# A change to a kernel

A Trainium2 kernel in Tile for eight cores. Each change is traced through the code before it is run; then its result is given, and at the end why.

## The inputs

From the reference program:

~~~python
kernel_name = 'mk_conv_preact_d2_conv_nchw512_9f81dd'
~~~

The reference program's inputs, by name, type and shape, before any split over the cores:

~~~text
x: bfloat16 [8, 512, 64, 64]
L0_conv_Wq: bfloat16 [512, 512]
L0_conv_bq: bfloat16 [512]
L0_conv_Wk: bfloat16 [512, 512]
L0_conv_bk: bfloat16 [512]
L0_conv_Wv: bfloat16 [512, 512]
L0_conv_bv: bfloat16 [512]
L1_conv_norm_g: bfloat16 [512]
L1_conv_norm_b: bfloat16 [512]
L1_conv_in_proj_w: bfloat16 [512, 128]
L1_conv_conv_w: bfloat16 [256, 4]
L1_conv_conv_b: bfloat16 [256]
L1_conv_x_proj_w: bfloat16 [40, 256]
L1_conv_dt_proj_w: bfloat16 [256, 8]
L1_conv_dt_proj_b: bfloat16 [256]
L1_conv_A_log: bfloat16 [256, 16]
L1_conv_D_param: bfloat16 [256]
L1_conv_out_proj_w: bfloat16 [128, 256]
L1_conv_proj_w: bfloat16 [512, 512]
L1_conv_proj_b: bfloat16 [512]
L1_conv_skip_scale: bfloat16 [1]
~~~

## The kernel

This version passes the check below.

~~~python
from contextlib import ExitStack
import concourse.bass as bass
import concourse.tile as tile
from concourse import mybir
from concourse.libnrt import PhysicalAddress, get_dma_mask_from_physical
from concourse.replica_groups import logical_to_physical_core_id
F = mybir.ActivationFunctionType
ALU = mybir.AluOpType
AX = mybir.AxisListType
f32 = mybir.dt.float32
bf = mybir.dt.bfloat16
ET = mybir.EngineType
N_CORES = 8
C = 512
NC4 = 4
L = 4096
TM = 1024
TB = [512, 1024, 1024, 1024, 512]
NBLK = len(TB)
T0 = [sum(TB[:i]) for i in range(NBLK)]
DH = 2
S = 16
CS = [2, 4, 6, 12]
NCS = len(CS)
GROUPS = [list(range(N_CORES))]
def input_shard_spec():
    return {"x": (("core_a", "core_b", "hbm"), None, None, None)}
def kernel(tc: tile.TileContext, ins: dict, outs: list) -> None:
    nc = tc.nc
    out = outs[0]
    with ExitStack() as ctx:
        ctx.enter_context(nc.allow_low_precision(reason="bf16 operands, fp32 accumulation"))
        ctx.enter_context(nc.allow_non_contiguous_dma(reason="small parameter columns"))
        _body(nc, tc, ins, out, ctx)
def _body(nc, tc, ins, out, ctx):
    const = ctx.enter_context(tc.tile_pool(name="const", bufs=1))
    dram = ctx.enter_context(tc.tile_pool(name="dram", bufs=1, space=bass.MemoryType.DRAM))
    psm = ctx.enter_context(tc.tile_pool(name="psm", bufs=2, space=bass.MemoryType.PSUM))
    every = [
        dram.tile([N_CORES, 128, NC4 * TB[b]], bf, name=f"every{b}", tag=f"every{b}") for b in range(NBLK)
    ]
    cc = ctx.enter_context(
        tc.collective(replica_groups=GROUPS, shared_outs=[e[:] for e in every], sems=NBLK + 1, alternate_barrier_sems=True)
    )
    ctx.enter_context(tc.manual_schedule())
    def P1(shape, dt, name):
        return const.tile(shape, dt, name=name, tag=name)
    def misc():
        return psm.tile([128, 512], f32, name="m", tag="m")
    pro = ctx.enter_context(ExitStack())
    prs = pro.enter_context(tc.tile_pool(name="pro", bufs=1))
    prp = pro.enter_context(tc.tile_pool(name="prp", bufs=1, space=bass.MemoryType.PSUM))
    def Q(shape, dt, name):
        return prs.tile(shape, dt, name=name, tag=name)
    x_sb = Q([128, NC4, L], bf, "x_sb")
    x0 = P1([128, NC4, TB[0]], bf, "x0")
    xin = ins["x"].rearrange("o (c p) h w -> p (o c) (h w)", p=128)
    for c in range(NC4):
        nc.sync.dma_start(out=x_sb[:, c], in_=xin[:, c])
    pid = nc.sync.partition_id()
    wq = Q([128, 4, 512], bf, "wq")
    wk = Q([128, 4, 512], bf, "wk")
    wv = Q([128, 4, 512], bf, "wv")
    pw = Q([128, 4, 512], bf, "pw")
    ipw = Q([128, 4, 128], bf, "ipw")
    for t_, k_ in ((wq, "L0_conv_Wq"), (wk, "L0_conv_Wk"), (wv, "L0_conv_Wv")):
        nc.sync.dma_start(out=t_[:], in_=ins[k_].rearrange("(n p) k -> p n k", p=128))
    bq_b = P1([128, 4], bf, "bq_b")
    nc.sync.dma_start(out=bq_b[:], in_=ins["L0_conv_bq"].rearrange("(n p) -> p n", p=128))
    nc.sync.dma_start(out=ipw[:], in_=ins["L1_conv_in_proj_w"].rearrange("(n p) k -> p n k", p=128))
    xpw = Q([40, 256], bf, "xpw")
    nc.sync.dma_start(out=xpw[:], in_=ins["L1_conv_x_proj_w"][:, :])
    dpw = Q([128, 2, 8], bf, "dpw")
    nc.sync.dma_start(out=dpw[:], in_=ins["L1_conv_dt_proj_w"].rearrange("(n p) k -> p n k", p=128))
    opw = Q([128, 256], bf, "opw")
    nc.sync.dma_start(out=opw[:], in_=ins["L1_conv_out_proj_w"][:, :])
    ident = P1([128, 128], bf, "ident")
    nc.gpsimd.memset(ident[:], 0.0)
    nc.gpsimd.affine_select(
        out=ident[:], in_=ident[:], compare_op=ALU.not_equal, fill=1.0,
        base=0, pattern=[[-1, 128]], channel_multiplier=1,
    )
    grp = P1([128, 128], f32, "grp")
    nc.gpsimd.memset(grp[:], 1.0 / (16.0 * L))
    g3 = grp[:].rearrange("p (a b) -> p a b", b=16)
    nc.gpsimd.affine_select(
        out=g3, in_=g3, compare_op=ALU.is_ge, fill=0.0,
        base=0, pattern=[[-16, 8], [0, 16]], channel_multiplier=1,
    )
    nc.gpsimd.affine_select(
        out=g3, in_=g3, compare_op=ALU.is_ge, fill=0.0,
        base=15, pattern=[[16, 8], [0, 16]], channel_multiplier=-1,
    )
    ones_c = P1([128, 128], bf, "ones_c")
    nc.vector.memset(ones_c[:], 1.0 / C)
    dummy = P1([128, 1], f32, "dummy")
    nc.vector.memset(dummy[:], 1.0)
    ztile = Q([128, 1024], bf, "ztile")
    nc.gpsimd.memset(ztile[:], 0.0)
    def col(name, n, src):
        raw = P1([128, n], bf, name + "_r")
        nc.sync.dma_start(out=raw[:], in_=src.rearrange("(n p) -> p n", p=128))
        o = P1([128, n], f32, name)
        return o, raw
    cols = {}
    for nm, n, k_ in (
        ("bv16", 4, "L0_conv_bv"), ("norm_g", 4, "L1_conv_norm_g"), ("norm_b", 4, "L1_conv_norm_b"),
        ("conv_b", 2, "L1_conv_conv_b"), ("dt_b", 2, "L1_conv_dt_proj_b"), ("dparam", 2, "L1_conv_D_param"),
        ("proj_b", 4, "L1_conv_proj_b"),
    ):
        cols[nm] = col(nm, n, ins[k_])
    conv_wr = P1([128, 2, 4], bf, "conv_wr")
    nc.sync.dma_start(out=conv_wr[:], in_=ins["L1_conv_conv_w"].rearrange("(n p) k -> p n k", p=128))
    alog = P1([128, 2, S], bf, "alog")
    nc.sync.dma_start(out=alog[:], in_=ins["L1_conv_A_log"].rearrange("(n p) k -> p n k", p=128))
    skip_r = P1([128, 1], bf, "skip_r")
    nc.sync.dma_start(out=skip_r[:], in_=ins["L1_conv_skip_scale"].rearrange("(a b) -> a b", b=1).broadcast_to([128, 1]))
    g_row = Q([128, 512], bf, "g_row")
    nc.sync.dma_start(out=g_row[:], in_=ins["L1_conv_norm_g"].rearrange("(a b) -> a b", a=1).broadcast_to([128, 512]))
    b_row = Q([128, 512], bf, "b_row")
    nc.sync.dma_start(out=b_row[:], in_=ins["L1_conv_norm_b"].rearrange("(a b) -> a b", a=1).broadcast_to([128, 512]))
    nc.sync.dma_start(out=pw[:], in_=ins["L1_conv_proj_w"].rearrange("(n p) k -> p n k", p=128))
    nc.sync.dma_start(out=x0[:], in_=xin[:, :, 0 : TB[0]])
    dgb = []
    for i in range(2):
        d = dram.tile([4, 128, 128 * S], bf, name=f"dgb{i}", tag=f"dgb{i}")
        for tt in range(4):
            nc.sync.dma_start(
                out=d[tt].rearrange("p (a f) -> p a f", a=2), in_=ztile[:].unsqueeze(1).broadcast_to([128, 2, 1024])
            )
        dgb.append(d)
    norm_g, norm_b, conv_b, dt_b, dparam, proj_b, bv16 = (
        cols[k_][0] for k_ in ("norm_g", "norm_b", "conv_b", "dt_b", "dparam", "proj_b", "bv16")
    )
    conv_w = P1([128, 2, 4], f32, "conv_w")
    skip_f = P1([128, 1], f32, "skip_f")
    A_neg = P1([128, 2, S], f32, "A_neg")
    skI = P1([128, 128], bf, "skI")
    dI = P1([128, 2, 128], bf, "dI")
    w_xi = P1([128, 4, 2, 128], bf, "w_xi")
    w_z = P1([128, 2, 128], bf, "w_z")
    w_xpA = P1([128, 2, 24], bf, "w_xpA")
    w_xpB = P1([128, 2, S + NCS], bf, "w_xpB")
    w_dt = P1([8, 256], bf, "w_dt")
    w_o = P1([128, 2, 128], bf, "w_o")
    w_p = P1([128, 4, 512], bf, "w_p")
    bias_o = P1([128, 4], f32, "bias_o")
    o_bf = P1([128, 4, 256], bf, "o_bf")
    r2 = P1([128, 4], f32, "r2")
    q2 = P1([128, 4], f32, "q2")
    nc.gpsimd.tensor_scalar(bv16[:], cols["bv16"][1][:], 16.0, None, ALU.mult)
    for nm in ("norm_g", "norm_b", "conv_b", "dt_b", "dparam", "proj_b"):
        nc.gpsimd.tensor_copy(cols[nm][0][:], cols[nm][1][:])
    nc.gpsimd.tensor_copy(conv_w[:], conv_wr[:])
    nc.gpsimd.tensor_copy(skip_f[:], skip_r[:])
    wc = Q([128, 4, 2, 128], bf, "wc")
    for k in range(4):
        for h in range(2):
            nc.gpsimd.tensor_scalar(wc[:, k, h], ipw[:, h], conv_w[:, h, k : k + 1], None, ALU.mult)
    nc.gpsimd.tensor_scalar(skI[:], ident[:], skip_f[:, 0:1], None, ALU.mult)
    for h in range(2):
        nc.gpsimd.tensor_scalar(dI[:, h], ident[:], dparam[:, h : h + 1], None, ALU.mult)
    pg = Q([128, 4, 512], bf, "pg")
    jb = Q([128, 4, 512], bf, "jb")
    rs = Q([128, 4], f32, "rs")
    bo = Q([128, 4], f32, "bo")
    def wtp(dst, src, rows, eng):
        ps = prp.tile([128, 1024], bf, name="wt", tag="wt", bufs=2)
        w = src[0].shape[0]
        for i, s_ in enumerate(src):
            nc.tensor.transpose(ps[:rows, i * w : (i + 1) * w], s_, ident[:w, :w])
        p = ps[:rows, : len(src) * w]
        if eng == "a":
            nc.scalar.copy(dst, p)
        else:
            nc.vector.tensor_copy(dst, p)
    xs16 = Q([128, 4, 256], f32, "xs16")
    st = Q([128, 4, 2], f32, "st")
    sqj = Q([128, L], bf, "sqj")
    xavp = [prp.tile([128, 2, 256], f32, name=f"xav{i}", tag=f"xav{i}", bufs=1) for i in range(2)]
    xsp = prp.tile([128, 2, 256], f32, name="xsp", tag="xsp", bufs=1)
    def xav_mm(c):
        v = x_sb[:, c].rearrange("p (a i w j) -> p a i w j", a=16, i=4, w=16)
        o = xavp[c // 2][:, c % 2].rearrange("p (a w) -> p a w", w=16)
        for i in range(4):
            for j in range(4):
                nc.tensor.matmul(o, ident[:], v[:, :, i, :, j], start=(i == 0 and j == 0), stop=(i == 3 and j == 3))
    def xs_mm(c):
        v = x_sb[:, c].rearrange("p (n k) -> p n k", k=16)
        for k in range(16):
            nc.tensor.matmul(xsp[:, c - 2], ident[:], v[:, :, k], start=(k == 0), stop=(k == 15))
    st3 = Q([128, 2], f32, "st3")
    HL = L // 2
    for c in range(3):
        nc.scalar.activation(sqj[:], x_sb[:, c], F.Square, accum_out=st[:, c, 1:2])
    nc.scalar.activation(sqj[:, :HL], x_sb[:, 3, :HL], F.Square, accum_out=st3[:, 0:1])
    for c in range(2):
        nc.vector.tensor_reduce(xs16[:, c], x_sb[:, c].rearrange("p (n k) -> p n k", k=16), AX.X, ALU.add)
    nc.vector.tensor_reduce(st[:, 0:2, 0], xs16[:, 0:2], AX.X, ALU.add)
    sqk = Q([128, HL], bf, "sqk")
    nc.vector.scalar_tensor_tensor(sqk[:], x_sb[:, 3, HL:], 1.0, x_sb[:, 3, HL:], ALU.mult, ALU.mult, accum_out=st3[:, 1:2])
    nc.vector.tensor_tensor(st[:, 3, 1:2], st3[:, 0:1], st3[:, 1:2], ALU.add)
    xav_mm(0)
    xav_mm(1)
    xav_mm(2)
    xs_mm(2)
    xs_mm(3)
    xav_mm(3)
    for c in (2, 3):
        nc.scalar.activation(xs16[:, c], xsp[:, c - 2], F.Copy, accum_out=st[:, c, 0:1])
    nc.scalar.activation(dummy[:], dummy[:], F.Abs_reciprocal_sqrt)
    def group_norm_coeffs(stats, r, q, nm):
        ps = misc()
        nc.tensor.matmul(ps[:, 0:8], grp[:], stats[:].rearrange("p c k -> p (c k)"), start=True, stop=True)
        mv = Q([128, 4, 2], f32, "mv" + nm)
        nc.vector.tensor_copy(mv[:].rearrange("p c k -> p (c k)"), ps[:, 0:8])
        va = Q([128, 4], f32, "va" + nm)
        nc.vector.tensor_tensor(va[:], mv[:, :, 0], mv[:, :, 0], ALU.mult)
        nc.vector.tensor_tensor(va[:], mv[:, :, 1], va[:], ALU.subtract)
        nc.vector.tensor_scalar(va[:], va[:], 0.0, 1e-5, ALU.max, ALU.add)
        nc.scalar.activation(r[:], va[:], F.Abs_reciprocal_sqrt)
        nc.vector.scalar_tensor_tensor(q[:], mv[:, :, 0], -1.0, r[:], ALU.mult, ALU.mult)
    r1 = Q([128, 4], f32, "r1")
    q1 = Q([128, 4], f32, "q1")
    group_norm_coeffs(st, r1, q1, "1")
    r1a = Q([128, 4], f32, "r1a")
    nc.vector.tensor_scalar(r1a[:], r1[:], 1.0 / 16.0, None, ALU.mult)
    q1b = Q([128, 4], f32, "q1b")
    nc.vector.tensor_scalar(q1b[:], q1[:], 16.0, None, ALU.mult)
    G = Q([128, 4, 512], bf, "G")
    for ci in range(4):
        ps = misc()
        for oi in range(4):
            nc.tensor.matmul(ps[:], wq[:, oi, ci * 128 : (ci + 1) * 128], wk[:, oi], start=(oi == 0), stop=(oi == 3))
        nc.scalar.copy(G[:, ci], ps[:])
    wkb = Q([128, 4], f32, "wkb")
    ps = misc()
    for ci in range(4):
        for oi in range(4):
            nc.tensor.matmul(ps[:, ci : ci + 1], wk[:, oi, ci * 128 : (ci + 1) * 128], bq_b[:, oi : oi + 1], start=(oi == 0), stop=(oi == 3))
    nc.scalar.copy(wkb[:], ps[:, 0:4])
    xa = Q([128, 4, 256], bf, "xa")
    xv = Q([128, 4, 256], bf, "xv")
    for c in range(NC4):
        nc.vector.tensor_scalar(xa[:, c], xavp[c // 2][:, c % 2], r1a[:, c : c + 1], q1[:, c : c + 1], ALU.mult, ALU.add)
    RT = Q([128, 4, 256], bf, "RT")
    for ci in range(4):
        ps = misc()
        for cj in range(4):
            nc.tensor.matmul(ps[:, :256], G[:, cj, ci * 128 : (ci + 1) * 128], xa[:, cj], start=(cj == 0), stop=(cj == 3))
        nc.scalar.activation(RT[:, ci], ps[:, :256], F.Identity, bias=wkb[:, ci : ci + 1])
    for c in range(NC4):
        nc.vector.tensor_scalar(xv[:, c], xs16[:, c], r1[:, c : c + 1], q1b[:, c : c + 1], ALU.mult, ALU.add)
    wvT = Q([128, 4, 512], bf, "wvT")
    for j in range(4):
        wtp(wvT[:, j], [wv[:, i, j * 128 : (j + 1) * 128] for i in range(4)], 128, "v")
    for oi in range(4):
        nc.vector.scalar_tensor_tensor(pg[:, oi], pw[:, oi], 1.0, g_row[:], ALU.mult, ALU.mult, accum_out=rs[:, oi : oi + 1])
    V = Q([128, 2, 512], bf, "V")
    AT = Q([128, 2, 256], bf, "AT")
    Ab = Q([128, 2, 256], bf, "Ab")
    isq = float(C) ** -0.5
    nc.scalar.activation(dummy[:], dummy[:], F.Exp)
    scp, mxs, es, sms = [], [], [], []
    for n in range(2):
        ps = misc()
        for ci in range(4):
            nc.tensor.matmul(ps[:, :256], RT[:, ci, n * 128 : (n + 1) * 128], xa[:, ci], start=(ci == 0), stop=(ci == 3))
        scp.append(ps)
    for n in range(2):
        mx = Q([128, 1], f32, f"mx{n}")
        nc.vector.tensor_reduce(mx[:], scp[n][:, :256], AX.X, ALU.max)
        nc.vector.tensor_scalar(mx[:], mx[:], -isq, None, ALU.mult)
        e = Q([128, 256], f32, f"e{n}")
        sm = Q([128, 1], f32, f"sm{n}")
        nc.scalar.activation(e[:], scp[n][:, :256], F.Exp, bias=mx[:, 0:1], scale=isq, accum_out=sm[:, 0:1])
        es.append(e)
        sms.append(sm)
    for n in range(2):
        nc.vector.reciprocal(sms[n][:], sms[n][:])
        nc.vector.tensor_scalar(Ab[:, n], es[n][:], sms[n][:, 0:1], None, ALU.mult)
    for oi in range(4):
        nc.vector.scalar_tensor_tensor(jb[:, oi], pw[:, oi], 1.0, b_row[:], ALU.mult, ALU.mult, accum_out=bo[:, oi : oi + 1])
    nc.vector.tensor_tensor(bias_o[:], bo[:], proj_b[:], ALU.add)
    nc.scalar.activation(A_neg[:], alog[:], F.Exp)
    nc.gpsimd.tensor_scalar(A_neg[:], A_neg[:], -1.0, None, ALU.mult)
    nc.scalar.activation(dummy[:], dummy[:], F.Abs_reciprocal_sqrt)
    for m in range(2):
        ps = prp.tile([128, 512], f32, name="wt", tag="wt", bufs=2)
        for ci in range(4):
            nc.tensor.matmul(ps[:], xv[:, ci, m * 128 : (m + 1) * 128], wvT[:, ci], start=(ci == 0), stop=(ci == 3))
        nc.scalar.copy(V[:, m], ps[:])
    for k in range(4):
        wtp(w_xi[:, k].rearrange("p h e -> p (h e)"), [wc[:, k, h] for h in range(2)], 128, "v")
    for m in range(2):
        wtp(AT[:, m], [Ab[:, n, m * 128 : (m + 1) * 128] for n in range(2)], 128, "v" if m else "a")
    st2 = Q([128, 4, 2], f32, "st2")
    so = Q([128, 4], f32, "so")
    so2 = Q([128, 4], f32, "so2")
    w1 = Q([128, 4, 256], f32, "w1")
    xs2 = Q([128, 4, 256], f32, "xs2")
    nc.vector.tensor_scalar(xs2[:], xs16[:], 2.0, None, ALU.mult)
    wtp(w_z[:].rearrange("p h e -> p (h e)"), [ipw[:, 2 + h] for h in range(2)], 128, "v")
    for h in range(2):
        ps = prp.tile([128, 1024], bf, name="wt", tag="wt", bufs=2)
        nc.tensor.transpose(ps[:, :40], xpw[:, h * 128 : (h + 1) * 128], ident[:40, :40])
        nc.vector.tensor_copy(w_xpA[:, h, 0:8], ps[:, 0:8])
        nc.vector.tensor_copy(w_xpB[:, h, 0:S], ps[:, 8:24])
        for i, s_ in enumerate(CS):
            nc.vector.tensor_copy(w_xpB[:, h, S + i : S + i + 1], ps[:, 24 + s_ : 25 + s_])
        nc.vector.tensor_copy(w_xpA[:, h, 8:24], ps[:, 24:40])
    wtp(w_dt[:], [dpw[:, h] for h in range(2)], 8, "v")
    wtp(w_o[:].rearrange("p h e -> p (h e)"), [opw[:, h * 128 : (h + 1) * 128] for h in range(2)], 128, "v")
    nc.vector.tensor_scalar(rs[:], rs[:], 1.0 / C, None, ALU.mult)
    for oi in range(4):
        nc.vector.tensor_scalar(pg[:, oi], pg[:, oi], rs[:, oi : oi + 1], None, ALU.subtract)
    for co in range(4):
        ps = misc()
        for m in range(2):
            nc.tensor.matmul(ps[:, :256], V[:, m, co * 128 : (co + 1) * 128], AT[:, m], start=(m == 0), stop=(m == 1))
        nc.scalar.activation(o_bf[:, co], ps[:, :256], F.Identity, bias=bv16[:, co : co + 1], accum_out=so[:, co : co + 1])
        nc.vector.scalar_tensor_tensor(w1[:, co], o_bf[:, co], 16.0, xs2[:, co], ALU.mult, ALU.add)
        nc.vector.scalar_tensor_tensor(w1[:, co], w1[:, co], 1.0, o_bf[:, co], ALU.mult, ALU.mult, accum_out=so2[:, co : co + 1])
    nc.vector.scalar_tensor_tensor(st2[:, :, 0], so[:], 16.0, st[:, :, 0], ALU.mult, ALU.add)
    nc.vector.tensor_tensor(st2[:, :, 1], st[:, :, 1], so2[:], ALU.add)
    group_norm_coeffs(st2, r2, q2, "2")
    for j in range(4):
        wtp(w_p[:, j], [pg[:, i, j * 128 : (j + 1) * 128] for i in range(4)], 128, "v")
    pro.close()
    _main(nc, tc, ctx, out, dict(locals()))
class _Act:
    FREE = (F.Identity, F.Copy, F.Square)
    def __init__(self, nc):
        self.nc, self.t, self.table = nc, 0.0, None
    def cost(self, out, func):
        n = 1
        for s_ in out.shape[1:]:
            n *= s_
        c = 0.19 + n * 0.00084
        if func not in self.FREE and func != self.table:
            c += 1.28
        return c
    def activation(self, out, in_, func, **kw):
        self.t += self.cost(out, func)
        if func not in self.FREE:
            self.table = func
        return self.nc.scalar.activation(out, in_, func, **kw)
    def copy(self, out, in_):
        self.t += self.cost(out, F.Copy)
        return self.nc.scalar.copy(out, in_)
def _main(nc, tc, ctx, out, g):
    sc = _Act(nc)
    x0, xin, ident, ones_c, dummy = g["x0"], g["xin"], g["ident"], g["ones_c"], g["dummy"]
    norm_g, norm_b, conv_b, dt_b = g["norm_g"], g["norm_b"], g["conv_b"], g["dt_b"]
    A_neg, skI, dI = g["A_neg"], g["skI"], g["dI"]
    w_xi, w_z, w_xpA, w_xpB, w_dt, w_o, w_p = (g[k] for k in ("w_xi", "w_z", "w_xpA", "w_xpB", "w_dt", "w_o", "w_p"))
    bias_o, o_bf, r2, q2, psm, const = (g[k] for k in ("bias_o", "o_bf", "r2", "q2", "psm", "const"))
    every, cc, pid, dgb = g["every"], g["cc"], g["pid"], g["dgb"]
    NK = NBLK * NC4
    UN = DH * S
    NU = NK * UN
    DA_BUFS = 6
    Y_LAG = 4
    CB_AHEAD = 3
    work = ctx.enter_context(tc.tile_pool(name="work", bufs=2))
    psu = ctx.enter_context(tc.tile_pool(name="psu", bufs=2, space=bass.MemoryType.PSUM))
    psy = ctx.enter_context(tc.tile_pool(name="psy", bufs=1, space=bass.MemoryType.PSUM))
    drs = ctx.enter_context(tc.tile_pool(name="drs", bufs=2, space=bass.MemoryType.DRAM))
    def misc():
        return psm.tile([128, 512], f32, name="m", tag="m")
    def miscb():
        return psm.tile([128, 1024], bf, name="mb", tag="m")
    def W(shape, dt, tag, bufs=2):
        return work.tile(shape, dt, name=tag, tag=tag, bufs=bufs)
    hstate = const.tile([128, NC4 * UN], bf, name="hstate", tag="hstate")
    dga, dgc = [], []
    ztile = W([128, TM], bf, "z", 6)
    nc.gpsimd.memset(ztile[:], 0.0)
    def dga_init():
        for i in range(2):
            d = g["dram"].tile([8, 128, 64 * S], bf, name=f"dga{i}", tag=f"dga{i}")
            for q in range(2):
                nc.sync.dma_start(
                    out=d[q * 4 : q * 4 + 4].rearrange("t p f -> p t f"), in_=ztile[:].unsqueeze(1).broadcast_to([128, 4, TM])
                )
            dga.append(d)
            e = g["dram"].tile([8, 128, 64 * NCS], bf, name=f"dgc{i}", tag=f"dgc{i}")
            nc.sync.dma_start(
                out=e[:].rearrange("t p f -> p t f"), in_=ztile[:, : 64 * NCS].unsqueeze(1).broadcast_to([128, 8, 64 * NCS])
            )
            dgc.append(e)
    dga_init()
    HS = [slice(j * 512, (j + 1) * 512) for j in range(2)]
    hooks = {}
    def at(n, f, *a):
        hooks.setdefault(n, []).append((f, a))
    def run_now(seq):
        for _, f, a in sorted(seq, key=lambda e: e[0]):
            f(*a)
    xn_t, st, ymt = {}, {}, {}
    soft = set()
    def stats_tasks(src, TL, need_mu, base, t_sq, add, first=False):
        nj = TL // 512
        b = {}
        def sq(j):
            s = W([128, NC4, 512], bf, "t4", 1)
            if first:
                for c in range(NC4):
                    nc.vector.tensor_tensor(s[:, c], src()[:, c, HS[j]], src()[:, c, HS[j]], ALU.mult)
            else:
                sc.activation(s[:], src()[:, :, HS[j]], F.Square)
            b["sq"] = s
        def pm(j):
            p = misc()
            for c in range(NC4):
                nc.tensor.matmul(p[:], ones_c[:], src()[:, c, HS[j]], start=(c == 0), stop=(c == 3))
            b["pm"] = p
        def m2(j):
            if j == 0:
                b["va"] = W([128, TM], f32, "va", 1)
                b["rstd"] = W([128, TM], bf, "rstd", 1)
                if need_mu:
                    b["mu"] = W([128, TM], bf, "mu", 1)
            sc.activation(b["va"][:, HS[j]], b["pm"][:], F.Square)
            if need_mu:
                sc.copy(b["mu"][:, HS[j]], b["pm"][:])
        def pq(j):
            p = misc()
            for c in range(NC4):
                nc.tensor.matmul(p[:], ones_c[:], b["sq"][:, c], start=(c == 0), stop=(c == 3))
            b["pq"] = p
        def va(j):
            v = b["va"][:, HS[j]]
            nc.vector.tensor_tensor(v, b["pq"][:], v, ALU.subtract)
            if j == nj - 1:
                v = b["va"][:, :TL]
                nc.vector.tensor_scalar(v, v, 0.0, 1e-5, ALU.max, ALU.add)
        def rsq():
            sc.activation(b["rstd"][:, :TL], b["va"][:, :TL], F.Abs_reciprocal_sqrt)
            if first:
                sc.activation(dummy[:], dummy[:], F.Silu)
        for j in range(nj):
            add(base + 2 * j, sq, j)
            add(base + 2 * j, pm, j)
            add(base + 2 * j + 1, m2, j)
            add(base + 2 * j + 1, pq, j)
            add(base + 2 * j + 2, va, j)
        add(max(t_sq, base + 2 * nj + 1), rsq)
        return b
    def ln_in_tasks(blk, t_h, t_st, t_sq, t_nm, add, add_rest=None):
        t0, TL = T0[blk], TB[blk]
        nj = TL // 512
        box = {}
        def xload():
            box["x"] = W([128, NC4, TL], bf, "xr", 1)
            nc.sync.dma_start(out=box["x"][:], in_=xin[:, :, t0 : t0 + TL])
        if blk == 0:
            box["x"] = x0
        else:
            add(t_h - 4, xload)
        def hp(c, j):
            if "hb" not in box:
                box["hb"] = W([128, NC4, TL], bf, "hb", 1)
            ps = misc()
            a = t0 + j * 512
            nc.tensor.matmul(ps[:], ident[:], box["x"][:, c, HS[j]], start=True, stop=False)
            ob = o_bf[:, c, a // 16 : a // 16 + 32].unsqueeze(2).broadcast_to([128, 32, 16])
            nc.tensor.matmul(ps[:].rearrange("p (a b) -> p a b", b=16), ident[:], ob, start=False, stop=True)
            box[c, j] = ps
        def ha(c, j):
            sc.activation(box["hb"][:, c, HS[j]], box.pop((c, j))[:], F.Identity, bias=q2[:, c : c + 1], scale=r2[:, c : c + 1])
        for c in range(NC4):
            for j in range(nj):
                add(t_h + c, hp, c, j)
            for j in range(nj):
                add(t_h + c + 1, ha, c, j)
        b = stats_tasks(lambda: box["hb"], TL, True, t_st, t_sq, add, add_rest is not None)
        def norm(c):
            xn = W([128, 3 + TM], bf, "xn", 6)
            if blk == 0:
                nc.vector.memset(xn[:, 0:3], 0.0)
            else:
                pT = TB[blk - 1]
                nc.vector.tensor_copy(xn[:, 0:3], xn_t[blk - 1, c][:, pT : pT + 3])
            d = box["hb"][:, c]
            nc.vector.tensor_tensor(d, d, b["mu"][:, :TL], ALU.subtract)
            nc.vector.tensor_tensor(d, d, b["rstd"][:, :TL], ALU.mult)
            xn_t[blk, c] = xn
        def xna(c):
            sc.activation(xn_t[blk, c][:, 3 : 3 + TL], box["hb"][:, c], F.Identity, bias=norm_b[:, c : c + 1], scale=norm_g[:, c : c + 1])
        for c in range(NC4):
            ad, t = (add, t_nm) if c == 0 or add_rest is None else (add_rest, 0)
            ad(t + c, norm, c)
            ad(t + c + 1, xna, c)
    def stage_a_tasks(k, w, add):
        blk, c = divmod(k, NC4)
        cur = TB[(k - 1) // NC4] if k else 512
        TL = TB[blk]
        nj = TL // 512
        wide = TL == 512
        NT = 4 if wide else 8
        dg = (dgb if wide else dga)[k % 2]
        d = {}
        st[k] = d
        ps_ = {}
        def alloc():
            d["xc"] = W([128, DH, TL], bf, "xc")
            d["zs"] = W([128, DH, TL], bf, "zs")
            d["dt"] = W([128, DH, TL], bf, "dt")
            d["dtxT"] = W([128, NT, 256], bf, "dtxT")
            d["diag"] = W([128, NT, 128 if wide else 64, S], bf, "diag")
            if not wide:
                d["dgC"] = W([128, NT, 64, NCS], bf, "dgC")
            d["cd"] = drs.tile([S, TL], bf, name="cd", tag="cd", bufs=2)
            d["xn"] = xn_t[blk, c]
        def s1p(h, j, z):
            ps = misc()
            xn = d["xn"]
            if z:
                nc.tensor.matmul(ps[:], w_z[:, h], xn[:, 3 + j * 512 : 515 + j * 512], start=True, stop=True)
            else:
                for tap in range(4):
                    nc.tensor.matmul(ps[:], w_xi[:, tap, h], xn[:, tap + j * 512 : tap + j * 512 + 512], start=(tap == 0), stop=(tap == 3))
            ps_[h, j, z] = ps
        def s1a(h, j, z):
            ps = ps_.pop((h, j, z))
            if z:
                sc.activation(d["zs"][:, h, HS[j]], ps[:], F.Silu)
            else:
                sc.activation(d["xc"][:, h, HS[j]], ps[:], F.Silu, bias=conv_b[:, h : h + 1])
        order = [(h, j, zz) for j in range(nj) for h in range(DH) for zz in range(2)]
        if k == 0:
            order = [(h, 0, zz) for zz in range(2) for h in range(DH)]
        no = len(order)
        add(w, alloc)
        add(w, s1p, *order[0])
        add(w, s1p, *order[1])
        nw = no // 2
        if k == 0:
            add(w + 1, s1a, *order[0])
            add(w + 1, s1a, *order[1])
            add(w + 1.6, s1p, *order[2])
            add(w + 1.7, s1p, *order[3])
            add(w + 1.8, s1a, *order[2])
            add(w + 2, s1a, *order[3])
        else:
            for i, o in enumerate(order):
                add(w + 1 + i // 2, s1a, *o)
                if i + 2 < no:
                    add(w + 1 + i // 2, s1p, *order[i + 2])
        def rp(j):
            if j == 0:
                d["rows"] = W([24, TL], bf, "rows", 1)
            ps = misc()
            for h in range(DH):
                nc.tensor.matmul(ps[:24], w_xpA[:, h], d["xc"][:, h, HS[j]], start=(h == 0), stop=(h == 1))
            ps_["r", j] = ps
        def ra(j):
            sc.copy(d["rows"][:, HS[j]], ps_.pop(("r", j))[:24])
        def cdd():
            nc.sync.dma_start(out=d["cd"][:], in_=d["rows"][8:24])
        def bp():
            ps = misc()
            SW = S if wide else S + NCS
            for tt in range(NT):
                for q in range(1 if wide else 2):
                    if wide:
                        sl, o = slice(tt * 128, tt * 128 + 128), ps[:, tt * SW : (tt + 1) * SW]
                    else:
                        sl, o = slice(q * 512 + tt * 64, q * 512 + tt * 64 + 64), ps[q * 64 : q * 64 + 64, tt * SW : (tt + 1) * SW]
                    for h in range(DH):
                        nc.tensor.matmul(o, d["xc"][:, h, sl], w_xpB[:, h, 0:SW], start=(h == 0), stop=(h == 1))
            ps_["b"] = ps
        def ba():
            SW = S if wide else S + NCS
            d["bT"] = W([128, NT, SW], bf, "bT", 1)
            sc.copy(d["bT"][:].rearrange("p t s -> p (t s)"), ps_.pop("b")[:, : NT * SW])
        def dgw():
            P = 128 if wide else 64
            for q in range(128 // P):
                v = dg[:, q * P : (q + 1) * P, 0:S]
                ap = [list(a) for a in v.ap]
                dst = bass.AP(v.tensor, v.offset, [[P * S + S, P], ap[0], [1, S]])
                nc.sync.dma_start(out=dst, in_=d["bT"][q * P : (q + 1) * P, :, 0:S])
                if not wide:
                    v = dgc[k % 2][:, q * P : (q + 1) * P, 0:NCS]
                    ap = [list(a) for a in v.ap]
                    dst = bass.AP(v.tensor, v.offset, [[P * NCS + NCS, P], ap[0], [1, NCS]])
                    nc.sync.dma_start(out=dst, in_=d["bT"][q * P : (q + 1) * P, :, S:])
        def dgcr():
            nc.sync.dma_start(
                out=d["dgC"][:].rearrange("p t i s -> p t (i s)"), in_=dgc[k % 2][:].rearrange("t p f -> p t f")
            )
        def dgr(tt):
            nc.sync.dma_start(out=d["diag"][:, tt], in_=dg[tt].rearrange("p (i s) -> p i s", s=S))
        def dgx(tt, eng):
            eng.tensor_tensor(
                d["diag"][:, tt], ident[:].unsqueeze(2).broadcast_to([128, 128, S]),
                d["bT"][:, tt].unsqueeze(1).broadcast_to([128, 128, S]), ALU.mult,
            )
        w2 = w + nw + 1
        if k == 0:
            w2 = w + 1.5
            add(w2, rp, 0)
            add(w2 + 0.15, ra, 0)
            add(w2 + 0.4, bp)
            add(w2 + 0.6, ba)
            add(w2 + 0.6, cdd)
            add(w2 + 0.6, dgw)
            add(w2 + 2.1, dgx, 2, nc.gpsimd)
            add(w2 + 2.1, dgx, 0, nc.vector)
            add(w2 + 2.2, dgr, 3)
        else:
            for j in range(nj):
                add(w2, rp, j)
                add(w2 + 1, ra, j)
            add(w2 + 1, bp)
            add(w2 + 2, ba)
            add(w2 + 2, cdd)
            add(w2 + 3, dgw)
            for tt in range(NT):
                add(w2 + 5 + tt, dgr, tt)
            if not wide:
                add(w2 + 9, dgcr)
        def dp(h, j):
            ps = misc()
            nc.tensor.matmul(ps[:], w_dt[:, h * 128 : (h + 1) * 128], d["rows"][0:8, HS[j]], start=True, stop=True)
            ps_["d", h, j] = ps
        def da(h, j):
            sc.activation(d["dt"][:, h, HS[j]], ps_.pop(("d", h, j))[:], F.Softplus, bias=dt_b[:, h : h + 1])
        w3 = w2 + 3
        if k == 0:
            add(w3 + 2, lambda: sc.activation(dummy[:], dummy[:], F.Exp))
            add(w3 + 5.1, dgx, 1, nc.vector)
        od = [(h, j) for h in range(DH) for j in range(nj)]
        add(w3, dp, *od[0])
        add(w3, dp, *od[1])
        for i, o in enumerate(od):
            add(w3 + 1, da, *o)
            if i + 2 < len(od):
                add(w3 + 1, dp, *od[i + 2])
        pe_ = nc.gpsimd if cur == 1024 else nc.vector
        def dx():
            d["dtx"] = W([128, DH, TL], bf, "t4", 1)
            for h in range(DH):
                pe_.tensor_tensor(d["dtx"][:, h], d["dt"][:, h], d["xc"][:, h], ALU.mult)
        def a0c():
            d["dt0"] = W([128, DH], f32, "dt0", 2)
            nc.gpsimd.tensor_copy(d["dt0"][:], d["dt"][:, :, 0])
        def a0e():
            d["a0"] = W([128, DH, S], f32, "a0", 2)
            for h in range(DH):
                sc.activation(d["a0"][:, h], A_neg[:, h], F.Exp, scale=d["dt0"][:, h : h + 1])
        def a0m():
            d["c0"] = W([128, UN], bf, "c0", 2)
            nc.gpsimd.tensor_tensor(
                d["c0"][:], d["a0"][:].rearrange("p h s -> p (h s)"), hstate[:, c * UN : (c + 1) * UN], ALU.mult
            )
        if blk > 0:
            add(w3 + 3, a0c)
            add(w3 + 5, a0e)
            add(w3 + 6, a0m)
        def tpp(tg):
            ps = miscb()
            for i in range(4):
                tt = tg * 4 + i
                for h in range(DH):
                    o = slice(i * 256 + h * 128, i * 256 + h * 128 + 128)
                    if wide:
                        nc.tensor.transpose(ps[:, o], d["dtx"][:, h, tt * 128 : tt * 128 + 128], ident[:])
                    else:
                        for q in range(2):
                            sl = d["dtx"][:, h, q * 512 + tt * 64 : q * 512 + tt * 64 + 64]
                            nc.tensor.transpose(ps[q * 64 : q * 64 + 64, o], sl, ident[:])
            ps_["t", tg] = ps
        def tpa(tg):
            sc.copy(d["dtxT"][:, tg * 4 : tg * 4 + 4].rearrange("p t d -> p (t d)"), ps_.pop(("t", tg))[:])
        w4 = w3 + (5 if k == 0 else 6 if cur == 1024 else 9 if wide else 7)
        add(w3 + (4 if k == 0 else 3 if cur == 1024 else 8 if wide else 6), dx)
        for tg in range(NT // 4):
            add(w4 + tg, tpp, tg)
            add(w4 + tg + 1, tpa, tg)
        soft.add(w3 + 1)
        return [w + 1 + i for i in range(nw)]
    def info(n):
        k, i = divmod(n, UN)
        h, s = divmod(i, S)
        return k, i, h, s, TB[k // NC4]
    def exp_u(n):
        k, i, h, s, TL = info(n)
        t = W([128, TM], f32, "dA", DA_BUFS)
        sc.activation(t[:, :TL], st[k]["dt"][:, h], F.Exp, scale=A_neg[:, h, s : s + 1])
        dA[n] = t
    def cb_u(n):
        k, i, h, s, TL = info(n)
        t = W([128, TM], bf, "cb", 6)
        nc.sync.dma_start(out=t[:, :TL], in_=st[k]["cd"][s : s + 1, :].broadcast_to([128, TL]))
        cb[n] = t
    def mm_u(n):
        k, i, h, s, TL = info(n)
        d = st[k]
        t = psu.tile([128, TM], f32, name="u", tag="u")
        hs = slice(h * 128, (h + 1) * 128)
        if TL == 512:
            for tt in range(4):
                f0 = tt == 0 and k >= NC4
                nc.tensor.matmul(t[:, tt * 128 : tt * 128 + 128], d["dtxT"][:, tt, hs], d["diag"][:, tt, :, s], start=True, stop=not f0)
                if f0:
                    nc.tensor.matmul(t[:, 0:1], ident[:], d["c0"][:, i : i + 1], start=False, stop=True)
        else:
            for tt in range(8):
                for q in range(2):
                    r = slice(q * 64, q * 64 + 64)
                    o = q * 512 + tt * 64
                    f0 = o == 0 and k >= NC4
                    nc.tensor.matmul(t[:, o : o + 64], d["dtxT"][r, tt, hs], d["diag"][r, tt, :, s], start=True, stop=not f0)
                    if f0:
                        nc.tensor.matmul(t[:, 0:1], ident[:], d["c0"][:, i : i + 1], start=False, stop=True)
        u[n] = t
    def scan_u(n):
        k, i, h, s, TL = info(n)
        blk, c = divmod(k, NC4)
        t = W([128, TM], bf, "hh", 5)
        nc.vector.tensor_tensor_scan(t[:, :TL], dA.pop(n)[:, :TL], u.pop(n)[:, :TL], 0.0, ALU.mult, ALU.add)
        hh[n] = t
    def is_c(n):
        k, i, h, s, TL = info(n)
        skip = {0: (12, 18, 20, 22, 28), 1: (12, 20), 2: (12, 20, 22, 28), 3: (12, 20)}[k % NC4]
        return TL == 1024 and s in CS and i not in skip
    def tp_c(n):
        ps = miscb()
        for tt in range(8):
            for q in range(2):
                sl = hh[n][:, q * 512 + tt * 64 : q * 512 + tt * 64 + 64]
                nc.tensor.transpose(ps[q * 64 : q * 64 + 64, tt * 128 : tt * 128 + 128], sl, ident[:])
        cps[n] = ps
    def cp_c(n):
        t = W([128, 8, 128], bf, "hT", 2)
        sc.copy(t[:].rearrange("p t d -> p (t d)"), cps.pop(n)[:])
        z[n] = t
    def z_u(n):
        k, i, h, s, TL = info(n)
        blk, c = divmod(k, NC4)
        if not is_c(n):
            t = W([128, TM], bf, "z", 6)
            nc.gpsimd.tensor_tensor(t[:, :TL], hh[n][:, :TL], cb.pop(n)[:, :TL], ALU.mult)
            z[n] = t
        if blk < NBLK - 1:
            idx = c * UN + i
            nc.gpsimd.tensor_copy(hstate[:, idx : idx + 1], hh[n][:, TL - 1 : TL])
    def y_u(n):
        k, i, h, s, TL = info(n)
        if s == 0:
            ybox[0] = psy.tile([128, TM], f32, name="y", tag="y")
        y = ybox[0]
        zz = z.pop(n)
        if is_c(n):
            for tt in range(8):
                for q in range(2):
                    r = slice(q * 64, q * 64 + 64)
                    o = q * 512 + tt * 64
                    nc.tensor.matmul(y[:, o : o + 64], zz[r, tt], st[k]["dgC"][r, tt, :, CS.index(s)], start=False, stop=False)
        for j in range(TL // 512):
            if not is_c(n):
                nc.tensor.matmul(y[:, HS[j]], ident[:], zz[:, HS[j]], start=(s == 0), stop=False)
            if s == S - 1:
                nc.tensor.matmul(y[:, HS[j]], dI[:, h], st[k]["xc"][:, h, HS[j]], start=False, stop=True)
    def ycopy(k, h):
        TL = TB[k // NC4]
        if h == 0:
            st[k]["yg"] = W([128, DH, TL], bf, "yg", 1)
        sc.copy(st[k]["yg"][:, h], ybox[0][:, :TL])
    def gate(k, h):
        v = st[k]["yg"][:, h]
        e = nc.gpsimd if TB[k // NC4] == 1024 else nc.vector
        e.tensor_tensor(v, v, st[k]["zs"][:, h], ALU.mult)
    def op_p(k, j):
        blk, c = divmod(k, NC4)
        d = st[k]
        ps = misc()
        for h in range(DH):
            nc.tensor.matmul(ps[:], w_o[:, h], d["yg"][:, h, HS[j]], start=(h == 0), stop=False)
        nc.tensor.matmul(ps[:], skI[:], d["xn"][:, 3 + j * 512 : 515 + j * 512], start=False, stop=True)
        d["op", j] = ps
    def op_a(k, j):
        blk, c = divmod(k, NC4)
        if c == 0 and j == 0:
            ymt[blk] = W([128, NC4, TB[blk]], bf, "ym", 1)
        sc.copy(ymt[blk][:, c, HS[j]], st[k].pop(("op", j))[:])
    def final_tasks(blk, t_st, t_sq, t_nm, t_pr, t_send, t_out, add, pieces, sp=1):
        t0, TL = T0[blk], TB[blk]
        nj = TL // 512
        box = {}
        b = stats_tasks(lambda: ymt[blk], TL, False, t_st, t_sq, add)
        def norm(c):
            v = ymt[blk][:, c]
            nc.vector.tensor_tensor(v, v, b["rstd"][:, :TL], ALU.mult)
        for c in range(NC4):
            add(t_nm + c // 2, norm, c)
        def xload():
            box["x"] = W([128, NC4, TL], bf, "xr", 1)
            nc.sync.dma_start(out=box["x"][:], in_=xin[:, :, t0 : t0 + TL])
        add(t_pr - 5, xload)
        def pp(o, j):
            if "osb" not in box:
                box["osb"] = W([128, NC4, TL], bf, "hb", 1)
            ym = ymt[blk]
            a = t0 + j * 512
            ps = misc()
            for c in range(NC4):
                nc.tensor.matmul(ps[:], w_p[:, c, o * 128 : (o + 1) * 128], ym[:, c, HS[j]], start=(c == 0), stop=False)
            nc.tensor.matmul(ps[:], ident[:], box["x"][:, o, HS[j]], start=False, stop=False)
            ob = o_bf[:, o, a // 16 : a // 16 + 32].unsqueeze(2).broadcast_to([128, 32, 16])
            nc.tensor.matmul(ps[:].rearrange("p (a b) -> p a b", b=16), ident[:], ob, start=False, stop=True)
            box[o, j] = ps
        def pa(o, j):
            sc.activation(box["osb"][:, o, HS[j]], box.pop((o, j))[:], F.Identity, bias=bias_o[:, o : o + 1])
        i = 0
        for o in range(NC4):
            for j in range(nj):
                t = t_pr + (sp[i] if isinstance(sp, tuple) else i * sp)
                add(t, pp, o, j)
                add(t + 1, pa, o, j)
                i += 1
        od = out.rearrange("r (c p) h w -> r c p (h w)", p=128)
        def send(pi, c0, c1):
            osb = box["osb"]
            recv = cc.sems[blk + pi]
            cols = slice(c0 * TL, c1 * TL)
            for arm in tc.SwitchCoreId([ET.Pool], n=128):
                rank = arm.logical % N_CORES
                root = logical_to_physical_core_id(arm.logical - rank)
                pa_ = PhysicalAddress.from_phys(root)
                cc.remote_dma(
                    every[blk][rank][:, cols], osb[:, c0:c1].rearrange("p c t -> p (c t)"), remote_sem=recv,
                    pid=pa_.pnc, routing_id=pa_.rid, dma_engine_mask=get_dma_mask_from_physical(arm.pa.phys, root),
                )
                if rank == 0:
                    inc = 0
                    for r in range(N_CORES):
                        src = logical_to_physical_core_id(arm.logical + r)
                        inc += bin(get_dma_mask_from_physical(src, root)).count("1")
                    cc.wait_inc(recv, inc, acquire=[every[blk][r][:, cols] for r in range(N_CORES)])
        def put(rc):
            with tc.If(pid == 0):
                for r, c0, c1 in rc:
                    nc.sync.dma_start(
                        out=od[r, c0:c1, :, t0 : t0 + TL].rearrange("c p t -> p c t"),
                        in_=every[blk][r][:, c0 * TL : c1 * TL].rearrange("p (c t) -> p c t", t=TL),
                    )
        if pieces == 1:
            add(t_send, send, 0, 0, NC4)
            allp = [(r, c, c + 1) for r in range(N_CORES) for c in range(NC4)]
            for i in range(0, 32, 2):
                add(t_out + 3 * (i // 2), put, allp[i : i + 2])
        else:
            h = NC4 // pieces
            for p in range(pieces):
                add(t_pr + nj * h * (p + 1), send, p, p * h, (p + 1) * h)
            for p in range(pieces):
                add(t_send + p, put, [(r, p * h, (p + 1) * h) for r in range(N_CORES)])
    dA, cb, u, hh, z, cps, ybox = {}, {}, {}, {}, {}, {}, [None]
    pre = []
    ln_in_tasks(0, 0, 5, 9, 11, lambda n, f, *a: pre.append((n, f, a)), at)
    stage_a_tasks(0, 20, lambda n, f, *a: pre.append((n, f, a)))
    run_now(pre)
    noexp = set()
    SIL = 12
    for k in range(NK):
        blk, c = divmod(k, NC4)
        o = k * UN
        nj = TB[(k - 1) // NC4] // 512
        if k > 0:
            at(o + 6, gate, k - 1, 1)
            for j in range(nj):
                at(o + 8, op_p, k - 1, j)
                at(o + 9, op_a, k - 1, j)
        at(o + 21, gate, k, 0)
        if c == 0 and blk > 0:
            if TB[blk] == 512:
                final_tasks(blk - 1, o + 9, o + 12, o + 14, o + 16, o + UN + 2, o + UN + 8, at, 1, 2)
            else:
                final_tasks(blk - 1, o + 9, o + 14, o + 15, o + 17, o + UN + 2, o + UN + 8, at, 1, (0, 2, 4, 5, 7, 8, 11, 13))
        if c == 2 and blk + 1 < NBLK:
            ln_in_tasks(blk + 1, o + 23, o + 28, o + 33, o + 34, at)
        if k + 1 < NK:
            noexp.update(stage_a_tasks(k + 1, o + SIL, at))
    for n in range(CB_AHEAD):
        cb_u(n)
    mm_u(0)
    ex = 0
    yn = 0
    fin = {}
    slot_end = 0.0
    sc.t = 0.0
    for n in range(NU + Y_LAG + 2):
        TL = info(min(n, NU - 1))[4]
        dur = 2.25 if TL == 1024 else 1.18
        slot_end = max(slot_end, fin.get(n, 0.0)) + dur
        sc.t = max(sc.t, slot_end - dur)
        if n + 1 < NU:
            mm_u(n + 1)
        while yn <= n - Y_LAG and yn <= NU:
            if yn % S == 0 and yn > 0 and ybox[0] is not None:
                kk, ii = divmod(yn - 1, UN)
                ycopy(kk, ii // S)
                ybox[0] = None
                break
            if yn == NU:
                break
            y_u(yn)
            yn += 1
        for f, a in hooks.pop(n, []):
            f(*a)
        if n > 0 and n - 1 < NU and is_c(n - 1):
            tp_c(n - 1)
        if n > 1 and n - 2 < NU and is_c(n - 2):
            cp_c(n - 2)
        while ex < NU and ex < n + DA_BUFS and (n not in noexp or ex <= n):
            c = 0.19 + TB[ex // UN // NC4] * 0.00084 + (0 if sc.table == F.Exp else 1.28)
            near = any(n + a in noexp or n + a in soft for a in (1, 2, 3))
            if n > 0 and ex > n + 1 and sc.t + c > slot_end + (1.5 if near else 0.5):
                break
            exp_u(ex)
            fin[ex] = sc.t
            ex += 1
        if n < NU:
            if n + CB_AHEAD < NU and not is_c(n + CB_AHEAD):
                cb_u(n + CB_AHEAD)
            scan_u(n)
            z_u(n)
            hh.pop(n - 2, None)
    assert not hooks, sorted(hooks)
    post = []
    def padd(n, f, *a):
        post.append((n, f, a))
    k = NK - 1
    padd(0, gate, k, 1)
    for j in range(TB[-1] // 512):
        padd(1, op_p, k, j)
        padd(2, op_a, k, j)
    final_tasks(NBLK - 1, 3, 7, 9, 11, 20, 21, padd, 2)
    run_now(post)
~~~

## The check

Each version is built for the chip and then run in the instruction-level simulator with its race detector on. The run must end, and the outputs must be finite and agree with the reference within bounds. A version can fail by a data race, a semaphore race, a deadlock, NaN or inf, wrong values, a read of memory that it has not written, or a refusal by the build. The simulator fills memory that was never written with NaN and refuses most reads of bytes that still belong to an earlier tile. Tile gives a tile its slot at its first write; tiles of one tag take their slots in the order in which the code first writes them, while other ready work may be reordered; a deadlock over slots is found when the kernel is built. The race detector takes semaphore waits and drains, with what follows from them, as order. Queue order serves between TensorE's matmuls and transposes, except in the row-tile case below; on another engine it does not order a compute instruction's write after an earlier compute instruction's read, whatever the distance. It also counts as data races, when nothing orders them, two engines on one PSUM bank and 32-partition quadrant, reads included; two matmuls from different row tiles of one tiling mode into one bank and quadrant; and two Pool instructions in which different Q7 cores both read or both write the same 16 partitions, the cores being counted from each operand's start partition. A wait on an engine's compute instruction covers its earlier compute instructions. Most reads of SBUF or PSUM bytes last written under another tensor's name are refused, padding included.

## Change 1, to the kernel above

~~~diff
--- before.py
+++ after.py
@@ -628,7 +628,7 @@
             ps_["d", h, j] = ps
         def da(h, j):
             sc.activation(d["dt"][:, h, HS[j]], ps_.pop(("d", h, j))[:], F.Softplus, bias=dt_b[:, h : h + 1])
-        w3 = w2 + 3
+        w3 = w2 + (3 if cur == 512 else 5)
         if k == 0:
             add(w3 + 2, lambda: sc.activation(dummy[:], dummy[:], F.Exp))
             add(w3 + 5.1, dgx, 1, nc.vector)
@@ -882,7 +882,7 @@
             else:
                 final_tasks(blk - 1, o + 9, o + 14, o + 15, o + 17, o + UN + 2, o + UN + 8, at, 1, (0, 2, 4, 5, 7, 8, 11, 13))
         if c == 2 and blk + 1 < NBLK:
-            ln_in_tasks(blk + 1, o + 23, o + 28, o + 33, o + 34, at)
+            ln_in_tasks(blk + 1, o + 23, o + (30 if TB[blk] == 1024 else 28), o + 35, o + 36, at)
         if k + 1 < NK:
             noexp.update(stage_a_tasks(k + 1, o + SIL, at))
     for n in range(CB_AHEAD):
~~~

### Trace

1. Hunks, in order.
   - Hunk 1: `w3` becomes `w2 + 5` when `cur` is 1024 and stays `w2 + 3` when it is 512. It moves `dp`/`da` (PSUM tag "m"), `dx` (tag "t4"), `a0c`/`a0e`/`a0m`, `tpp`/`tpa` (tag "m") and the `soft` entry.
   - Hunk 2: in `ln_in_tasks`, `t_st` goes 28→30 for 1024 blocks, `t_sq` 33→35 and `t_nm` 34→36. It moves `sq` (tag "t4"), `pm`/`pq` (tag "m"), `rsq`, `norm` and `xna`. `t_h` stays `o + 23`.

2. Ticks for cur = TL = 1024, relative to `o`. w = 12, nw = 4, w2 = 17, w3 = 22 (was 20). So `dp` first pair is at 22, all `da` and the second `dp` pair at 23, `dx` at 25, and w4 = w3+6 = 28. `tpp` is at 28 and 29, `tpa` at 29 and 30.

3. Are the results ready for the next chunk? `mm_u(o+32)` is called at the head of tick 31, after `tpa` at 30. `a0m` lands at 28, before the use of `c0`. `exp_u` for unit o+32 needs `ex < n + DA_BUFS`, so tick 27 at the earliest, after `da` at 23. This closes.

4. Does "t4" (one slot) cross between `dtx` and `sq`? `dtx` is written at 25 and last read by `tpp` at 29; `sq(0)` is at 30. For block 0, cur = 512 and wide: w3 = 18, `dx` at 26, `tpp` at 27, `sq` at 28. Both orders close.

5. Statistics tail: with base 30 and nj = 2, `va(1)` is at 34 and `rsq` at max(35, 35) = 35. Norms run at 36 to 39 and `xna` to 40, that is o'+8 of the next chunk. The next `stage_a` reads `xn` from o'+12. This closes.

6. PSUM tag "m" has two slots: `psm = ... tc.tile_pool(name="psm", bufs=2`. `misc()` and `miscb()` share them. Question: does the moved `dp`/`da` group meet another user at 22 and 23?
   - c = 0: `final_tasks` places `pp` at 17 + (0, 2, 4, 5, 7, …), so at 21, 22 and 24. Tick 22 runs `pa`, `pp`, `dp`, `dp`; tick 23 starts with `pa`, then `da0`. The second `dp` waits only for that `pa`, which stands ahead of every `da` on ScalarE. No cycle.
   - c = 1 and 3: unit 22 puts `tp_c` at 23 after the hooks, and `cp_c` at 24. All four `da` come earlier. No cycle.

7. c = 2, `blk` 1, k = 6, next block 2 with nj = 2. `ln_in_tasks` does `add(t_h + c, hp, c, j)` for c = 0, j = 0, 1 at tick 23, and `ha` for these at `t_h + c + 1` = 24. It is called before `stage_a_tasks(k + 1, o + SIL, at)`, and hooks run in insertion order. Tick 22 has therefore written dp0 and dp1, and tick 23 is:
   hp(0,0), hp(0,1), da0, dp2, da1, dp3, da2, da3.
   Tick 24 then has ha(0,0) and ha(0,1).

8. Slots by hand:
   - dp0 and dp1 fill both.
   - hp(0,0) takes the slot that da0 frees; hp(0,1) takes the one that da1 frees.
   - dp2 comes third in first-write order and finds both slots held by hp tiles, whose only readers are `ha`.
   - ScalarE's stream is da0, da1, da2, da3, then ha(0,0). da2 reads dp2.
   So dp2 waits for ha(0,0), ha(0,0) sits behind da2, and da2 waits for dp2: a cycle. The Trainium skill's TensorE page says ScalarE is strict FIFO, so the queue cannot overtake.

9. Can the choice of slot avoid it? Giving out any free slot does not help, since both are taken by hp. With one foreign tile it would work: dp3 could reuse dp2's slot after da2. For block 3 followed by block 4, nj = 1 gives one hp tile, so that place survives. Blocks 1 and 2 do not.

10. Did the old ticks have this? With w3 = 20, all four `da` were at 21, two ticks before hp. Then hp(0,0) and hp(0,1) were drained at 24 with no `dp` in between. The collision is new.

11. Could reordering release it? It would need ha(0,0) traced ahead of da2 on ScalarE. The body enters `tc.manual_schedule()`, whose handling is not printed; its name and the hand-placed ticks point to program order being kept. Any such move is the remaining uncertainty.

12. Weighing: the "t4", `xn` and `c0` moves close on their ticks. The "m" cycle at k = 6 and again at k = 10 does not depend on timing once the issue order stands. The forecast is a slot deadlock reported when the kernel is built.

Verdict before the run: it deadlocks (chance of passing: 10 in 100).

### Result

The version deadlocked.

~~~text
concourse.bass_interp.DeadlockException: Deadlock detected!
Tile m_6902 (needed by I-6903, InstMatmult from kernel.py::627) is waiting for a slot of tag 'm' (without tag= or offset=, a tile's tag is its name) of pool 'psm' (bufs=2); all of that tag's slots are held by m_6894, m_6897.
Tile cb_7111 (needed by I-7112, InstDMACopy from kernel.py::697) is waiting for a slot of tag 'cb' (without tag= or offset=, a tile's tag is its name) of pool 'work' (bufs=6); all of that tag's slots are held by cb_6866, cb_6909, cb_6945, cb_6986, cb_7025, cb_7060.
If the tiles on a line above must be live at the same time, raise bufs= for their tag or give some of them another tag.
Core 0, ins I-6906, InstMatmult from kernel.py::627 deadlocked waiting for instruction I-6903, InstMatmult from kernel.py::627 to start in instruction I-6906
Core 0, ins I-6907, InstActivation from kernel.py::347 deadlocked waiting for instruction I-6903, InstMatmult from kernel.py::627 to complete in instruction I-6907
Core 0, ins I-6908, InstActivation from kernel.py::347 deadlocked waiting for instruction I-6906, InstMatmult from kernel.py::627 to complete in instruction I-6908
Core 0, ins I-6908, InstActivation from kernel.py::347 deadlocked waiting for instruction I-6907, InstActivation from kernel.py::347 to start in instruction I-6908
Core 0, ins I-6917, InstMatmult from kernel.py::716 deadlocked waiting for instruction I-6906, InstMatmult from kernel.py::627 to start in instruction I-6917
Core 0, ins I-6918, InstMatmult from kernel.py::718 deadlocked waiting for instruction I-6917, InstMatmult from kernel.py::716 to start in instruction I-6918
Core 0, ins I-6919, InstMatmult from kernel.py::716 deadlocked waiting for instruction I-6918, InstMatmult from kernel.py::718 to start in instruction I-6919
Core 0, ins I-6919, InstMatmult from kernel.py::716 deadlocked waiting for instruction I-6917, InstMatmult from kernel.py::716 to start in instruction I-6919
[cut]
~~~

## Trying a fix

Steps 7 and 8 found it: m_6902 at line 627 is `dp2`, m_6894 and m_6897 are the two `hp` tiles, and I-6907 and I-6908 at line 347 are likely their `ha` readers. Starting `hp` one tick later in 1024-wide blocks keeps both delays.

~~~diff
--- before.py
+++ after.py
@@ -883,5 +883,5 @@
                 final_tasks(blk - 1, o + 9, o + 14, o + 15, o + 17, o + UN + 2, o + UN + 8, at, 1, (0, 2, 4, 5, 7, 8, 11, 13))
         if c == 2 and blk + 1 < NBLK:
-            ln_in_tasks(blk + 1, o + 23, o + (30 if TB[blk] == 1024 else 28), o + 35, o + 36, at)
+            ln_in_tasks(blk + 1, o + (24 if TB[blk] == 1024 else 23), o + (30 if TB[blk] == 1024 else 28), o + 35, o + 36, at)
         if k + 1 < NK:
             noexp.update(stage_a_tasks(k + 1, o + SIL, at))
~~~

All `da` now precede the first `hp` at tick 24, so `dp2` and `dp3` wait only for `da0` and `da1`. The last `ha` pair lands at 28, ahead of `tpp` in the same tick and before `sq` at 30. `xload` moves to 20. Block 0 keeps tick 23. The remaining risk is a later fault that the first deadlock hid, in the moved statistics or the last blocks; the traced orders there close. Chance of passing: 88 in 100.

The patched version passed the check.

The run confirms that starting `hp` at 24 cures the cycle for the check; the patched version was not run on a chip. One reading in the try's cause is false: I-6907 waits for I-6903 "to complete" and I-6908 for I-6906, both at line 627, so they are likely `da2` and `da3`, not `ha`. It gives up `hp` at 23. Calling `stage_a_tasks` before `ln_in_tasks` is another possible place to mend, which was not run. Neither hunk was tested alone.

## Why change 1 failed

The rule comes from the code and the check's text: a tag's tiles take slots in code order, so no tile of tag "m" (`psm`, `bufs=2`) may wait for a slot whose freeing read is queued behind that tile's own reader.

In the passing kernel `w3` was 20 where `cur` and `TL` are both 1024, and every `da` sat at 21, two ticks before `hp`.

On a chip. The build stops while the instructions are being ordered, so no program exists and nothing reaches a chip.

The trace in hindsight. The forecast was right. Step 8 decided it, resting on the tick order in step 7; both hold.

Step 11 rested on the unprinted handling of `manual_schedule()`. The result settles that doubt for this place: the cycle formed, and no reordering released the slots. The message does not name the chunk; k = 6 is likely, as the first `c == 2` chunk with `cur` 1024. The repeat at k = 10 (step 12) and the survival at k = 14, before the last 512 block (step 9), were not shown on the failing version. The patched version also starts `hp` at 24 at k = 14, so its pass does not test step 9's reading of that place.

To carry over. When a shift moves one user of a tag with few slots onto or past another, list the first writes and the freeing reads in the order in which the code issues them; among the hooks of one tick here that is hook-registration order. Check that no tile waits for a slot whose freeing read stands, directly or through other waits, behind that tile's own reader.
